# A change to a kernel

A Trainium2 kernel in raw Bass. Each change is traced through the code before it is run; then its result is given, and at the end why.

## The inputs

From the reference program:

~~~python
kernel_name = 'mk_gnn_ffn_d2_gnn_r8_f85f87'
~~~

The reference program's inputs, by name, type and shape:

~~~text
x: float32 [6250, 256]
src: int32 [200000]
dst: int32 [200000]
L0_gnn_W: float32 [256, 8, 32]
L0_gnn_att_src: float32 [8, 32]
L0_gnn_att_dst: float32 [8, 32]
L0_gnn_bias: float32 [256]
L0_ffn_gamma: float32 [256]
L0_ffn_beta: float32 [256]
L0_ffn_Wr: float32 [256, 8]
L0_ffn_br: float32 [8]
L0_ffn_W1: float32 [8, 256, 512]
L0_ffn_b1: float32 [8, 512]
L0_ffn_W2: float32 [8, 512, 256]
L0_ffn_b2: float32 [8, 256]
L1_gnn_W_f: float32 [128, 256]
L1_gnn_W_b: float32 [128, 256]
L1_gnn_bias_param: float32 [256]
L1_ffn_gate_w: float32 [256, 8]
L1_ffn_gate_b: float32 [8]
L1_ffn_w1: float32 [8, 256, 1024]
L1_ffn_b1: float32 [8, 1024]
L1_ffn_w2: float32 [8, 1024, 256]
L1_ffn_b2: float32 [8, 256]
~~~

## The kernel

This version passes the check below. Parts that the changes do not touch are left out, as marked.

~~~python
from contextlib import ExitStack
import concourse.bass as bass
from concourse import mybir
F32 = mybir.dt.float32
BF16 = mybir.dt.bfloat16
I32 = mybir.dt.int32
ALU = mybir.AluOpType
ACT = mybir.ActivationFunctionType
AX = mybir.AxisListType
P = 128
EPS = 1e-5
NEG_BIG = -1.0e38
CH = 16
ZCOLS = 1024
SUB = 2
STEPS = 8
TILES = STEPS * SUB
TOK1 = 256
# ... lines 19 to 24 stand in the diff
FAR_SRC = 64 * P
class Shapes:
    def __init__(self, x, src, gat_W, w1, w2):
        self.N, self.D = x.shape
        self.E = src.shape[0]
        self.H = gat_W.shape[1]
        self.HD = gat_W.shape[2]
        self.NT = -(-self.N // P)
# ... lines 33 to 38 left out
        self.W = self.H * self.HW + 1
        self.G1 = (2 * self.N + self.NX1 * (TOK1 - 1)) // TOK1
# ... lines 41 to 43 left out
        self.BG = -(-(self.BLOCKS + 1) // P)
        self.PARTS = -(-self.E // P)
        self.PG = -(-self.PARTS // P)
        self.BATCH = -(-(self.BLOCKS + self.NT) // STEPS)
# ... lines 48 to 54 left out
class Core:
    def __init__(self, nc, ctx):
        self.nc, self.ctx = nc, ctx
        self.used = []
    def sem(self, name):
        self.used.append(self.nc.alloc_semaphore(name))
        return self.used[-1]
# ... lines 62 to 65 left out
    def sems(self, name, n):
        return [self.sem(f"{name}_{j}") for j in range(n)]
    def sb(self, ctx, name, shape, dt=F32):
        return ctx.enter_context(self.nc.sbuf_tensor(name, shape, dt))
    def ps(self, ctx, name, shape, dt=F32):
        return ctx.enter_context(self.nc.psum_tensor(name, shape, dt))
    def dram(self, name, shape, dt=F32):
        return self.nc.dram_tensor(name, shape, dt, kind="Internal").ap()
class Chain:
    def __init__(self, eng, sem, start=0):
        self.eng, self.sem, self.n = eng, sem, start
# ... lines 77 to 79 left out
    def link(self, ins):
        self.mark(ins)
        self.eng.wait_ge(self.sem, self.n)
    def join(self):
        self.eng.wait_ge(self.sem, self.n)
class RoundTable:
    def __init__(self, nc, engine, row, depth, lag, top):
        self.nc, self.engine, self.row, self.depth, self.lag, self.top = nc, engine, row, depth, lag, top
# ... lines 88 to 97 left out
def staged(eng, steps, stages, depth, tables=()):
    def tick(i, j):
        for s, stage in stages:
            back, slot = (0, j - s) if j >= s else (1, j - s + depth)
            if not isinstance(i, int):
                stage(i - back, slot, i * depth + (j - s), False)
            elif 0 <= i * depth + j - s < steps:
                stage(i - back, slot, i * depth + j - s, i == back)
    def fetch(i):
        for table in tables:
            table.fetch(i)
    rounds = steps // depth
    for i in range(2):
        fetch(i)
        for j in range(depth):
            tick(i, j)
    with eng.Fori(2, rounds) as i:
        fetch(i)
        for j in range(depth):
            tick(i, j)
    if any(lag for lag, _ in stages):
        fetch(rounds)
    for j in range(max(lag for lag, _ in stages)):
        tick(rounds, j)
def rows_of(dram, S):
    full = dram[0:(S.NT - 1) * P, :].rearrange("(i p) d -> p i d", p=P)
    tail = dram[(S.NT - 1) * P:S.N, :]
    return full, tail
def setup(k, S, ins, C, pj):
    nc = k.nc
    ld = k.sem("weights_loaded")
    io = k.sem("iota_written")
# ... lines 130 to 203 left out
def project_nodes(k, S, C, tag, x_res, rhs, n_out, out_sb, xn_all=None, affine=None, zeroed=(), xn_rows=None, final=None):
# ... lines 205 to 217 left out
    with ExitStack() as ctx:
        zf = k.sb(ctx, f"{tag}_slot_zeros", [P, ZCOLS]) if zeroed else None
        st = k.sb(ctx, f"{tag}_stats", [P, GROUP, 6])
# ... lines 221 to 227 left out
        po = k.ps(ctx, f"{tag}_po", [P, 2, 512])
# ... lines 229 to 353 left out
class Projection:
    FIRST = 4
    def __init__(self, k, S, C, T, ctx, x, x_dram):
        self.nc, self.S, self.C, self.T, self.x, self.x_dram = k.nc, S, C, T, x, x_dram
# ... lines 358 to 369 left out
        self.st = k.sb(ctx, "x_stats", [P, S.NT, 6])
# ... lines 371 to 374 left out
        S = self.S
# ... lines 376 to 378 left out
        self.rest = k.sb(ctx, "terms_rest", [P, GROUP, S.H])
        self.pt = k.ps(ctx, "x_T_ps", [P, 2, 512])
        self.po = k.ps(ctx, "gat_products_ps", [P, 2, 512])
    def pad(self, pool):
        pool.memset(self.x[:, self.S.NT - 1, :], 0.0).then_inc(self.xl, 1)
    def load(self, act):
        S = self.S
        act.wait_ge(self.xl, 1)
        full, tail = rows_of(self.x_dram, S)
        for g in range(S.NT // GROUP):
            hi = min((g + 1) * GROUP, S.NT - 1)
            act.dma_start(self.x[:, g * GROUP:hi, :], full[:, g * GROUP:hi, :]).then_inc(self.xl, 16)
        act.dma_start(self.x[0:S.TAIL, S.NT - 1, :], tail).then_inc(self.xl, 16)
    def half(self, n):
        cut = self.FIRST * GROUP
        return (0, cut) if n == 0 else (cut, self.S.NT)
    def statistics(self, dve, n):
        lo, hi = self.half(n)
# ... lines 397 to 401 left out
        dve.nop(nofuse=True)
        for t in range(lo, hi):
            dve.bn_aggr(self.mv[:, t, :], self.st[:, t, :]).then_inc(self.ls, 1)
    def root(self, act, n):
        lo, hi = self.half(n)
        act.wait_ge(self.ls, 2 * hi)
        self.nc.scalar.activation(self.sd[:, lo:hi], self.mv[:, lo:hi, 1], ACT.Sqrt, bias=self.C.eps[:, 0:1]).then_inc(self.rt, 1)
    def scales(self, dve, n):
        lo, hi = self.half(n)
        dve.wait_ge(self.rt, n + 1)
        dve.reciprocal(self.rs[:, lo:hi], self.sd[:, lo:hi]).then_inc(self.rc, 1)
# ... lines 413 to 438 left out
    def copy(self, act, g):
# ... lines 440 to 445 left out
        for t in range(first, first + GROUP):
# ... lines 447 to 449 left out
            self.nc.scalar.copy(self.pr[:, t, :], self.po[:, t % 2, 0:self.n_out]).then_inc(self.ev, 1)
    def terms(self, dve, g):
        S = self.S
# ... lines 453 to 459 left out
        dve.memset(self.pr[:, at, S.W - 1:S.W], 1.0).then_inc(self.tm, 1)
# ... lines 461 to 463 left out
    def store(self, sp, g):
        S = self.S
        a, b = g * GROUP, (g + 1) * GROUP
        sp.wait_ge(self.tm, g + 1)
        sp.dma_start(self.T.h[a * P:b * P, :].rearrange("(i p) d -> p i d", p=P), self.pr[:, a:b, 0:S.W]).then_inc(self.hs, 16)
    def stored(self, sp):
        sp.wait_ge(self.hs, 16 * (self.S.NT // GROUP))
def edge_lists(k, S, ins, T, pj):
    nc = k.nc
    BG = S.BG
    full = S.E // (BLK * P)
    rest = S.BLOCKS - 1 - full * P
    tail = S.E - (S.BLOCKS - 1) * BLK
    assert full == BG - 1 and 0 < rest < P - 1 and 0 < tail < BLK
    pd = k.sem("edge_pads_written")
    ld = k.sem("edge_lists_loaded")
    ch = k.sem("edge_lists_chain")
    st = k.sem("edge_lists_stored")
    with ExitStack() as ctx:
# ... lines 483 to 485 left out
        low = k.sb(ctx, "src_low", [P, BG, BLK])
        val = k.sb(ctx, "edge_code", [P, BG, BLK])
        sf = k.sb(ctx, "src_float", [P, BG, BLK])
        df = k.sb(ctx, "dst_float", [P, BG, BLK])
        fs = k.sb(ctx, "starts_flag", [P, BG, BLK])
# ... lines 491 to 496 stand in the diff
        own = slice(1, 1 + BLK)
        def cells(first, pitch, parts, groups):
            return bass.AP(tensor=dst.tensor, offset=first, ap=[[pitch, parts], [P * BLK, groups], [1, 1]])
        @block.gpsimd
        def _(pool):
# ... lines 502 to 507 stand in the diff
            (si[0:rest, full, :], src[at:at + rest * BLK].rearrange("(p e) -> p e", e=BLK)),
            (di[0:rest, full, own], dst[at:at + rest * BLK].rearrange("(p e) -> p e", e=BLK)),
            (si[rest:rest + 1, full, 0:tail], src[S.E - tail:S.E].rearrange("(p e) -> p e", p=1)),
            (di[rest:rest + 1, full, 1:1 + tail], dst[S.E - tail:S.E].rearrange("(p e) -> p e", p=1)),
            (di[1:P, 0:full, 0:1], cells(BLK - 1, BLK, P - 1, full)),
# ... lines 513 to 518 left out
        def _(sp):
            sp.wait_ge(pd, 3)
            for out, data in loads:
                sp.dma_start(out, data, allow_slow_non_contiguous=True).then_inc(ld, 16)
            def rows(dram, a):
# ... lines 524 to 539 stand in the diff
            def flat(t):
                return t[:, :, :].rearrange("p g e -> p (g e)")
            dve.wait_ge(pd, 3)
            dve.wait_ge(ld, 16 * len(loads))
# ... lines 544 to 561 left out
        def _(act):
            pj.root(act, 0)
# ... lines 564 to 576 stand in the diff
        self.cr = k.sem("codes_local")
# ... lines 578 to 599 stand in the diff
        def put(n, s, row, sem):
            sp.wait_ge(self.tc, n + 1)
            sp.nop(nofuse=True)
            sp.dma_start(self.T.codes[bass.ds(s, 1), :, :].rearrange("a p c -> p (a c)"), row).then_inc(sem, 16)
# ... lines 604 to 608 left out
    def stored(self, sp):
        for m in range(2):
            sp.wait_ge(self.cs[m], 16 * (self.S.G1 // 2))
        sp.wait_ge(self.xs, 16 * self.rest)
    def gather(self, pool, t):
        def take(s, out, sem):
            pool.indirect_dma_start(
                out=out.rearrange("p a e -> p (a e)"), out_offset=None, in_=self.T.gnn[:, :],
                in_offset=bass.IndirectOffsetOnAxis(ap=self.C.vpart[:, s:s + 1], axis=0)).then_inc(sem, 16)
        if t >= 2:
            pool.wait_ge(self.tp, self.order(t - 2) + 1)
# ... lines 620 to 644 stand in the diff
            for x in self.rest_at(t):
                s = self.S.G1 + x
                dve.wait_ge(self.xg, 16 * self.rest)
# ... lines 648 to 660 stand in the diff
            if not isinstance(n, int) or n >= 1:
                pe.wait_ge(self.tc, n)
            for a in range(2):
# ... lines 664 to 672 stand in the diff
        return stage
    def copy(self, act):
        def stage(i, b, t, first):
            act.wait_ge(self.tp, self.order(t) + 1)
            if not isinstance(t, int) or t >= 2:
                act.wait_ge(self.cs[b], i * 16)
            self.nc.scalar.copy(self.row[:, b, :], self.pt[:, 0:2 * P]).then_inc(self.tc, 1)
            for x in self.rest_at(t):
# ... lines 681 to 694 stand in the diff
    PB, PG, W = S.PARTS, S.PG, S.NT
    ld = k.sem("block_ends_loaded")
    ul = k.sem("part_ends_loaded")
    pd = k.sem("part_pads_written")
    zr = k.sem("zeros_written")
    ch = k.sem("tables_chain")
    io = k.sem("tables_iota")
# ... lines 702 to 714 left out
    sg = k.sems("step_rows_gathered", SG)
# ... lines 716 to 720 left out
    with ExitStack() as ctx:
# ... lines 722 to 736 left out
        sb = k.sb(ctx, "step_block", [P, SG])
# ... lines 738 to 746 left out
        pc = k.sb(ctx, "part_units_summed", [P, PG])
# ... lines 748 to 762 left out
        half = -(-NB // 2)
# ... lines 764 to 766 left out
        def ends_of(first, n, out):
            rows, rest = n // PG, n % PG
            lo = -(-max(-first, 0) // P)
# ... lines 770 to 837 left out
        def _(dve):
# ... lines 839 to 915 left out
            dve.nop(nofuse=True).then_inc(bi, 1)
# ... lines 917 to 929 left out
        def _(pe):
            pj.multiply(pe, 0)
            pe.wait_ge(ut, 1)
            pe.matmul(pg[:, A_OFF:A_OFF + 1], C.upper[:, :], pc[:, PG - 1:PG], start=True, stop=True).then_inc(uo, 1)
            pe.wait_ge(rr, 1)
            for n in range(4):
# ... lines 936 to 938 left out
                pe.matmul(pw[:, n % 2, 0:hi - lo], C.ones[0:1, :], row[:, a, lo:hi], start=True, stop=True).then_inc(bp, 1)
# ... lines 940 to 949 left out
            steps = us_r[:, :, :].rearrange("p s c -> p (s c)")
# ... lines 951 to 953 left out
            pe.matmul(pg[:, A_COL:A_COL + 2 * NQ], C.ones[:, :], steps, start=True, stop=True).then_inc(uc, 1)
# ... lines 955 to 971 left out
def gat_edges(k, S, C, T, acc):
    nc = k.nc
    H, HD, HW, W, NT = S.H, S.HD, S.HW, S.W, S.NT
    NB = S.BATCH
    RING = 4
    FEATS = W - 1
    TH = TILES * H
    PIECES = 3
    BANKS = 4
    PART = TILES // 4
    CHAIN = 9
    io = k.sem("gat_iota")
    cn = k.sem("gat_constants_ready")
    wt = k.sem("gat_windows_loaded")
    li = k.sems("gat_sources_loaded", RING)
    lg = k.sems("gat_flags_loaded", RING)
    lt = k.sems("gat_targets_loaded", 2)
    ga = k.sems("gat_rows_gathered", RING)
# ... lines 990 to 1004 left out
    ex = k.sem("gat_numerators_ready")
    ms = k.sem("gat_messages_ready")
    rp = k.sem("gat_rescale_ready")
    rs = k.sem("gat_window_rescaled")
# ... lines 1009 to 1014 stand in the diff
        fl = k.sb(ctx, "gat_flags", [TH, RING, 2, P])
        lst = k.sb(ctx, "gat_least", [H, RING, 2, TILES])
        loc = k.sb(ctx, "gat_targets", [P, 2, TILES * P], BF16)
        g = k.sb(ctx, "gat_rows", [P, RING, TILES, W])
        oT = k.sb(ctx, "gat_onehot_T", [P, TILES, P], BF16)
# ... lines 1020 to 1031 left out
        car = k.sb(ctx, "gat_carries", [TH, 2])
        junk = k.sb(ctx, "gat_junk", [TH, 2, TILES])
        u = k.sb(ctx, "gat_src_terms", [P, TH])
        v = k.sb(ctx, "gat_dst_terms", [P, TILES, H])
# ... lines 1036 to 1044 stand in the diff
        block = ctx.enter_context(nc.Block())
        A_TOT, A_CAR, A_PREV, A_RES = 0, 2 * TILES, 4 * TILES, 4 * TILES + H
        def until(eng, sem, value):
            if not isinstance(value, int) or value > 0:
                eng.wait_ge(sem, value)
# ... lines 1050 to 1063 left out
        def _(sp):
            sp.dma_start(tab[:, :], T.window.rearrange("(b k) -> b k", b=1)).then_inc(wt, 16)
            def turn(n):
                sp.wait_ge(ot, n + 1)
                sp.nop(nofuse=True)
                until(sp, oc, n)
                sp.nop(nofuse=True)
                sp.dma_start_transpose(ob[:, :, :], oT[:, :, :].rearrange("p t e -> p (t e)")).then_inc(tr, 16)
            def slot(n, i, a):
                b = a % RING
# ... lines 1074 to 1079 stand in the diff
                sp.dma_start(idx[:, b, :], C.sources[:, :, :, :].rearrange("p j k t -> p (j k t)")[:, bass.ds(n * TILES, TILES)]).then_inc(li[b], 16)
                if a >= RING:
                    sp.wait_ge(mx, n - (RING - 1))
                    sp.nop(nofuse=True)
# ... lines 1084 to 1086 left out
                sp.dma_start(lst[:, b, :, :], T.least[:, bass.ds(n * TILES, TILES)].partition_broadcast(H)).then_inc(lg[b], 16)
# ... lines 1088 to 1094 left out
        def _(pool):
            pool.iota(sel_i[:, :], pattern=[[H, TILES]], base=0, channel_multiplier=-1).then_inc(io, 1)
            def slot(n, i, a):
# ... lines 1098 to 1100 left out
                if a >= RING:
                    pool.wait_ge(sc, n * STEPS - STEPS * (RING - 1))
                    pool.nop(nofuse=True)
                for t in range(TILES):
                    pool.indirect_dma_start(
                        out=g[:, b, t, :], out_offset=None, in_=T.h[:, :],
                        in_offset=bass.IndirectOffsetOnAxis(ap=idx[:, b, t:t + 1], axis=0)).then_inc(ga[b], 16)
            rounds(pool, slot, 0)
        @block.scalar
        def _(act):
            act.wait_ge(cn, 7)
            def src_terms(k, i, a):
                b = a % RING
                act.wait_ge(ga[b], i * (16 * TILES) + 16 * TILES)
                nc.scalar.copy(u[:, :].rearrange("p (t h) -> p t h", h=H),
                               g[:, b, :, 0:FEATS].rearrange("p t (h c) -> p t h c", c=HW)[:, :, :, HD]).then_inc(us, 1)
            def numerators(k, a):
# ... lines 1118 to 1122 left out
                nc.scalar.activation(f[:, a % 2, :], q[0:1, TH:TH + H], ACT.Exp).then_inc(ex, 1)
# ... lines 1124 to 1131 left out
            def onehots(n, a):
                b = a % RING
                if a >= RING:
                    act.wait_ge(sc, n * STEPS - STEPS * (RING - 1))
                act.wait_ge(tr, n * 16 + 16)
                nc.scalar.copy(o[:, b, :, :], ob[:, :, :]).then_inc(oc, 1)
# ... lines 1138 to 1147 left out
        def _(dve):
            dve.wait_ge(io, 1)
            dve.tensor_copy(run[:, 0, 0:TILES], sel_i[:, :]).then_inc(cn, 1)
            dve.memset(cb[:, :, :, :], NEG_BIG).then_inc(cn, 1)
            dve.memset(z[:, :], 0.0).then_inc(cn, 1)
# ... lines 1153 to 1158 stand in the diff
            dve.tensor_scalar(run[:, 1, 0:TILES], run[:, 0, 0:TILES], -float(H), None, ALU.is_gt).then_inc(cn, 1)
            dve.wait_ge(cn, 9)
            dve.tensor_tensor(tsel[:, :], tsel[:, :], run[:, 1, 0:TILES], ALU.mult).then_inc(cn, 1)
            dve.wait_ge(cn, 10)
            dve.tensor_reduce(esel[:, :], C.ident[:, :].rearrange("p (t h) -> p h t", h=H), AX.X, ALU.add).then_inc(cn, 1)
            dve.wait_ge(wt, 16)
# ... lines 1165 to 1170 stand in the diff
                dve.wait_ge(xt, k + 1)
                dve.tensor_tensor_scan(run[:, 0, :], fl[:, b, 0, :], pX, NEG_BIG, ALU.add, ALU.max).then_inc(ch, 1)
# ... lines 1173 to 1201 left out
            def exponents(k, a):
# ... lines 1203 to 1206 left out
                dve.tensor_tensor(z[:, 0:TH], u[:, :], v[:, :, :].rearrange("p t h -> p (t h)"), ALU.add).then_inc(ch, 1)
                dve.tensor_tensor(z[:, TH:2 * TH], pM, v[:, :, :].rearrange("p t h -> p (t h)"), ALU.add).then_inc(ch, 1)
                dve.tensor_tensor(z[0:1, 2 * TH:], pH[0:1, A_PREV:A_PREV + H], v[0:1, 0, :], ALU.add).then_inc(ch, 1)
# ... lines 1210 to 1215 left out
                dve.tensor_tensor(q[0:1, TH:], z[0:1, 2 * TH:], z[0:1, TH:TH + H], ALU.subtract).then_inc(eq, 1)
# ... lines 1217 to 1232 left out
            def add(j, s, w):
                dve.wait_ge(sc, j * STEPS + (s + 1))
                if s:
                    dve.wait_ge(ad, j * STEPS + s)
                else:
                    dve.wait_ge(rs, j + 1)
                dve.tensor_tensor(window(w), window(w), po[:, s % BANKS, 0:W], ALU.add).then_inc(ad, 1)
            def slot(n, i, a):
                chain, now, tail = 1 <= a <= NB, 2 <= a <= NB + 1, 3 <= a <= NB + 2
                h = STEPS // 2
                if now and tail:
                    w = windows(mybir.EngineType.DVE, (n - 3) * STEPS + h, STEPS)
                elif now:
# ... lines 1246 to 1251 stand in the diff
                    for s in (h, h + 1):
                        add(n - 3, s, w[s - h])
                if now:
# ... lines 1255 to 1272 left out
                    exponents(n - 1, a - 1)
                if now:
# ... lines 1275 to 1280 stand in the diff
            pe.transpose(pXM[0:H, 0, :], esel[:, :], C.ident[:, :]).then_inc(cn, 1)
            pe.wait_ge(cn, 13)
# ... lines 1283 to 1310 left out
            def scatter(j, a, s):
# ... lines 1312 to 1315 left out
                    pe.wait_ge(oc, j + 1)
                until(pe, ad, j * STEPS + (s + 1 - BANKS))
                for t in range(SUB):
# ... lines 1319 to 1324 stand in the diff
                for t in range(TILES):
                    last = pe.matmul(pV[:, t, :, :].rearrange("p s h -> p (s h)"), oT[:, t, :],
                                     C.adst[:, bass.ds(w[t // SUB], 1), :].rearrange("p a h -> p (a h)"),
                                     start=True, stop=True)
                last.then_inc(pv, 1)
            def slot(n, i, a):
                chain, now, tail = 1 <= a <= NB, 2 <= a <= NB + 1, 3 <= a <= NB + 2
                h = STEPS // 2
                if a < NB:
                    w = windows(mybir.EngineType.PE, n * STEPS, STEPS)
                if now:
# ... lines 1336 to 1341 stand in the diff
                if chain:
                    move_totals(n - 1)
                if now:
# ... lines 1345 to 1358 left out
class AttentionRows:
    def __init__(self, k, S, C, T, ctx, acc, x_res, xn, x_dram):
        self.nc, self.S, self.C, self.acc, self.x_res, self.xn, self.x_dram = k.nc, S, C, acc, x_res, xn, x_dram
        self.y1 = T.y1
        self.groups = S.NT // GROUP
        self.feats = S.W - 1
        self.pm = k.sem("residual_pad_clear")
        self.xl = k.sems("residual_x_loaded", self.groups)
# ... lines 1367 to 1375 left out
    def load(self, sp):
        full, tail = rows_of(self.x_dram, self.S)
        sp.wait_ge(self.pm, 1)
        for g in range(self.groups):
            a, b = g * GROUP, min((g + 1) * GROUP, self.S.NT - 1)
            sp.dma_start(self.xn[:, a:b, :], full[:, a:b, :]).then_inc(self.xl[g], 16)
        sp.dma_start(self.xn[0:self.S.TAIL, self.S.NT - 1, :], tail).then_inc(self.xl[self.groups - 1], 16)
        sp.wait_ge(self.zm, 1)
        self.filled = zero_fill(sp, [self.y1[0:2 * self.S.ROWS, :], *self.more], self.zf, self.zs)
    def loaded(self, sp):
        sp.wait_ge(self.zs, self.filled)
    def turn(self, pe, g):
        pass
    def add(self, pool):
        S = self.S
        pool.memset(self.xn[:, S.NT - 1, :], 0.0).then_inc(self.pm, 1)
        pool.memset(self.zf[:, :], 0.0).then_inc(self.zm, 1)
        for g in range(self.groups):
            pool.wait_ge(self.ym, g + 1)
            y = self.y[:, g % 2, :, :]
            pool.tensor_tensor(y, y, self.C.gat_bias[:, :].unsqueeze(1).to_broadcast([P, GROUP, S.D]), ALU.add).then_inc(self.yb, 1)
    def divide(self, dve, g):
        S = self.S
# ... lines 1399 to 1408 left out
        dve.tensor_tensor(self.y[:, g % 2, :, :].rearrange("p n (h d) -> p n h d", h=S.H), heads[:, at, :, 0:S.HD],
                          self.den[:, at, :].unsqueeze(3).to_broadcast([P, GROUP, S.H, S.HD]), ALU.mult).then_inc(self.ym, 1)
    def make(self, dve, g):
# ... lines 1412 to 1417 left out
        dve.wait_ge(self.xl[g], 32 if g == self.groups - 1 else 16)
# ... lines 1419 to 1421 left out
def rows_and_logits(k, S, C, tag, front, x_res, rhs, n_out, logits, xn, xn_rows, affine):
    nc = k.nc
    NG = S.NT // GROUP
# ... lines 1425 to 1433 left out
    with ExitStack() as ctx:
        st = k.sb(ctx, f"{tag}_stats", [P, S.NT, 6])
# ... lines 1436 to 1440 left out
        po = k.ps(ctx, f"{tag}_po", [P, 2, 512])
# ... lines 1442 to 1480 left out
        def _(act):
# ... lines 1482 to 1488 left out
            def turned(t):
                act.wait_ge(tp, t + 1)
                data = pt[:, t % 2, 0:2 * P].rearrange("p (c n) -> p c n", c=2)
# ... lines 1492 to 1542 left out
def combine_and_split(k, S, C, T, weight, rows, x_res, z, zb3):
    nc = k.nc
    NG, W = S.NT // GROUP, S.D
# ... lines 1546 to 1559 left out
    pc = k.sem("pieces_copied")
# ... lines 1561 to 1563 left out
    with ExitStack() as ctx:
        deg = k.sb(ctx, "degree_root", [P, 2, S.NT])
        y = k.sb(ctx, "mid_taken", [P, 2, 2, GROUP, W])
        st = k.sb(ctx, "mid_stats", [P, GROUP, 6])
# ... lines 1568 to 1575 left out
        po = k.ps(ctx, "mid_products_ps", [P, 2, 512])
# ... lines 1577 to 1582 left out
        def _(sp):
            def load(g):
                if g >= 2:
                    sp.wait_ge(xa, 2 * (g - 1))
                for n in range(2):
                    own = rows[n * S.ROWS:(n + 1) * S.ROWS, :].rearrange("(i p) d -> p i d", p=P)
                    sp.dma_start(y[:, g % 2, n, :, :], own[:, at(g), :]).then_inc(gt[g], 16)
# ... lines 1590 to 1608 left out
        def _(act):
# ... lines 1610 to 1622 left out
            def products(g):
                turned(g * GROUP)
                for t in tiles(g):
# ... lines 1626 to 1628 left out
                    for a in range(2):
                        half = slice(a * P, (a + 1) * P)
                        last = nc.scalar.activation(z[:, t, half], po[:, t % 2, half], ACT.Copy, scale=C.dinv[:, a, t:t + 1])
                    last.then_inc(ev, 1)
            def piece(g, n):
                if n:
                    act.wait_ge(rr, 2 * g + n)
                    data = r[:, :, :]
                else:
# ... lines 1638 to 1640 left out
                    data = z[:, at(g), :]
# ... lines 1642 to 1661 left out
        def _(dve):
# ... lines 1663 to 1686 left out
            def residual(g):
                steps = 2 * GROUP + 1
                dve.wait_ge(ev, (g + 1) * GROUP)
                for t in tiles(g):
                    for a in range(2):
                        half = slice(a * P, (a + 1) * P)
# ... lines 1693 to 1697 left out
            def rest(g, n):
# ... lines 1699 to 1702 left out
                data = z[:, at(g), :] if n == 1 else r[:, :, :]
# ... lines 1704 to 1739 left out
def gnn_dense(k, S, C, T, z, x_res, zb3, acc):
    nc = k.nc
    NT, NQ, NC = S.NT, S.SUPER, CHUNKS
    SLOTS = 4
# ... lines 1744 to 1747 left out
    HITS = 2
    PAIRS = CHUNK * DUO // HITS
    PARTS = 2 * NT // GROUP
# ... lines 1751 to 1759 left out
    io = k.sem("dense_iota")
    cl = k.sems("codes_loaded", SLOTS)
# ... lines 1762 to 1772 left out
    with ExitStack() as ctx:
# ... lines 1774 to 1786 left out
        py = k.ps(ctx, "back_ps", [P, 2, 512])
# ... lines 1788 to 1790 left out
        def until(eng, sem, value):
            if not isinstance(value, int) or value > 0:
                eng.wait_ge(sem, value)
# ... lines 1794 to 1806 left out
        def _(sp):
            def load(q):
                if q >= SLOTS:
                    sp.wait_ge(oh, NC // DUO * (q - SLOTS + 1))
                sp.dma_start(ct[:, q % SLOTS, :, :].rearrange("p a u -> p (a u)"), T.codes[q, :, :])\
                  .then_inc(cl[q % SLOTS], 16)
            def turn(q):
                sp.wait_ge(ae, NC * (q + 1))
                if q:
                    sp.wait_ge(te, 16 * q)
                if q >= SLOTS:
                    sp.wait_ge(yf, PARTS * ((q - SLOTS) // 2 + 1))
                sp.dma_start_transpose(AV[:, q % SLOTS, :].rearrange("p (h n) -> p h n", h=NT),
                                       AT[:, q % 2, :, :].rearrange("p h v -> p (h v)")).then_inc(te, 16)
# ... lines 1821 to 1837 left out
        def _(dve):
# ... lines 1839 to 1844 left out
            def onehots(q, r, k, c):
                n = c // DUO % SLOTS
                if c == 0:
                    dve.wait_ge(cl[k % SLOTS], r * 16 + 16)
                until(dve, bu, q * NC + (c + DUO - DUO * SLOTS))
                at = slice(CHUNK * c, CHUNK * (c + DUO))
                for out, w, a in ((ol, P, 1), (oj, NT, 0)):
                    shape = [P, PAIRS, w, HITS]
                    last = dve.tensor_tensor(out[:, n, :, :, :],
                                             ct[:, k % SLOTS, a, at].rearrange("p (u t) -> p u t", t=HITS).unsqueeze(2)
                                             .to_broadcast(shape),
                                             io_b[:, 0:w, :].unsqueeze(1).to_broadcast(shape), ALU.is_equal)
                last.then_inc(oh, 1)
# ... lines 1858 to 1877 left out
            def sums(q, k, c):
                if c == MERGE and 2 <= k <= NQ + 1:
                    add_back(q, k)
                if 3 <= k <= NQ + 2:
                    for g in front_done[c]:
                        add_front(q, k, g)
                if c == NC - 1 and 1 <= k <= NQ:
                    sum_back(q, k)
# ... lines 1886 to 1961 left out
def gnn_finish(k, S, C, T, z, acc, x_res):
    nc = k.nc
    NT = S.NT
# ... lines 1965 to 1971 left out
    with ExitStack() as ctx:
# ... lines 1973 to 1991 left out
        def _(dve):
            for n, (a, b) in enumerate(parts):
                shape = [P, b - a, P]
# ... lines 1995 to 2014 left out
class Final:
    OPS = 6
    def __init__(self, k, S, T, ctx, out, tiles):
        self.S, self.T, self.out = S, T, out
# ... lines 2019 to 2023 left out
    def keep(self, sp, x_res):
        S = self.S
        sp.dma_start(self.T.x.rearrange("(i p) d -> p i d", p=P), x_res).then_inc(self.xs, 16)
        full, tail = rows_of(self.out, S)
        sp.dma_start(full, x_res[:, 0:S.NT - 1, :]).then_inc(self.os, 16)
        sp.dma_start(tail, x_res[0:S.TAIL, S.NT - 1, :]).then_inc(self.os, 16)
# ... lines 2030 to 2033 left out
        NT = self.S.NT
# ... lines 2035 to 2038 left out
    def tiles(self, k, ctx, Q):
        D = self.S.D
# ... lines 2041 to 2047 left out
        self.cl = k.sb(ctx, "out_clamped", [P, D])
# ... lines 2049 to 2073 left out
    def outs(self, dve, i, b, t, product, bias, rows, made, ready):
# ... lines 2075 to 2097 left out
def route(k, S, C, tag, tok, logits, bias, choices, n_exp, capacity, src_of, dst_of, weight, gtab, final=None):
    nc = k.nc
    NT, X = S.NT, n_exp
    groups = S.G1 if capacity is None else S.G2
# ... lines 2102 to 2106 left out
    io = k.sem(f"{tag}_route_iota")
# ... lines 2108 to 2110 left out
    RING = 4
    with ExitStack() as ctx:
# ... lines 2113 to 2116 left out
        both = k.sb(ctx, f"{tag}_both", [P, NT, X])
# ... lines 2118 to 2134 left out
        hi = k.sb(ctx, f"{tag}_slot_tile", [P, choices, NT])
        lo = k.sb(ctx, f"{tag}_slot_lane", [P, choices, NT])
# ... lines 2137 to 2279 left out
def experts(k, S, C, tag, tok, groups, F, func, xn, y, src_of, dst_of, w1, b1, w2, b2, expert_of, tables, affine=None, final=None):
# ... lines 2281 to 2283 left out
    D = S.D
# ... lines 2285 to 2293 left out
    with ExitStack() as ctx:
# ... lines 2295 to 2304 left out
        py = k.ps(ctx, f"{tag}_out_ps", [P, 2, 512])
        side = DenseTables(k, S, C, tables, ctx) if tables is not None else None
# ... lines 2307 to 2311 left out
        def _(sp):
            def load(i, b, t, first):
                e = expert_of(sp, t)
                if not first:
                    sp.wait_ge(yc, (t - 1) * Q)
                    sp.nop(nofuse=True)
                sp.dma_start(w1s[:, b, :, :], w1[bass.ds(e, 1), :, :].rearrange("a (c p) f -> p (a c) f", p=P)).then_inc(wl[b], 16)
                sp.dma_start(b1s[:, b, :], b1[bass.ds(e, 1), :].rearrange("a (p c) -> p (a c)", p=P)).then_inc(wl[b], 16)
                sp.dma_start(w2s[:, b, :, :], w2[bass.ds(e, 1), :, :].rearrange("a (p c) d -> p (a c) d", p=P)).then_inc(wl[b], 16)
                sp.dma_start(b2s[:, b, :], b2[bass.ds(e, 1), :].rearrange("a d -> (a d)").partition_broadcast(P)).then_inc(wl[b], 16)
# ... lines 2322 to 2327 left out
        def _(pool):
            def take(t):
                if t >= 2:
                    pool.wait_ge(tp, 2 * (t - 1))
                for q in range(Q):
                    pool.indirect_dma_start(
                        out=xr[:, t % 2, q, :], out_offset=None, in_=xn[:, :],
                        in_offset=bass.IndirectOffsetOnAxis(ap=src_of[:, t * Q + q:t * Q + q + 1], axis=0)).then_inc(xl[t % 2], 16)
# ... lines 2336 to 2352 left out
            for b in range(2):
                pool.wait_ge(ys[b], 16 * Q * (groups // 2))
        @block.tensor
        def _(pe):
            def turn(i, b, t, first):
                pe.wait_ge(xl[b], i * (16 * Q) + 16 * Q)
                if not (first and b == 0):
                    pe.wait_ge(tc, t * 2)
                for c in range(2):
                    for q in range(Q):
                        last = pe.transpose(px[:, c, q * P:(q + 1) * P], xr[:, b, q, c * P:(c + 1) * P], C.ident[:, :])
                    last.then_inc(tp, 1)
            def hidden(i, b, t, first):
# ... lines 2366 to 2374 left out
            def outs(i, b, t, first):
# ... lines 2376 to 2381 left out
                                         start=f == 0, stop=f == FC - 1)
                    last.then_inc(yp, 1)
# ... lines 2384 to 2391 stand in the diff
                for f in range(FC):
                    act.wait_ge(hp, t * FC + (f + 1))
                    if f == 0 and not (first and b == 0):
                        act.wait_ge(yp, t * Q)
                    nc.scalar.activation(hT[:, f, :], ph[:, f % 2, 0:tok], func, bias=b1s[:, b, f:f + 1]).then_inc(hc, 1)
# ... lines 2397 to 2403 stand in the diff
            def turned(i, b, t, first):
                for c in range(2):
# ... lines 2406 to 2413 left out
            def outs(i, b, t, first):
# ... lines 2415 to 2422 left out
            if final is not None:
                dve.memset(final.lim[:, :], 0.0)
# ... lines 2425 to 2434 stand in the diff
    S = Shapes(ins["x"], ins["src"], ins["L0_gnn_W"], ins["L0_ffn_W1"], ins["L1_ffn_w1"])
    NT, D, H = S.NT, S.D, S.H
    with ExitStack() as top:
        k = Core(nc, top)
        C, T = Namespace(), Namespace()
        C.ident = k.sb(top, "ident", [P, P])
        C.ones = k.sb(top, "ones", [P, P])
        C.iota = k.sb(top, "iota", [P, P])
        C.upper = k.sb(top, "upper", [P, P])
        C.lower = k.sb(top, "lower", [P, P])
        C.wiota = k.sb(top, "wiota", [P, NT])
        C.eps = k.sb(top, "eps", [P, 1])
        C.one = k.sb(top, "one", [P, 1])
        C.waug = k.sb(top, "w_aug", [P, 2, D + 2 * H])
        C.wfb = k.sb(top, "w_fb", [P, 2, D])
        C.wr = k.sb(top, "w_router", [P, 2, S.NX1])
        C.wg = k.sb(top, "w_gate", [P, 2, S.NX2])
        C.br = k.sb(top, "b_router", [P, S.NX1])
        C.bg = k.sb(top, "b_gate", [P, S.NX2])
        C.gat_bias = k.sb(top, "gat_bias", [P, D])
        C.gnn_bias = k.sb(top, "gnn_bias", [P, D])
        C.gamma = k.sb(top, "gamma", [P, 2])
        C.beta = k.sb(top, "beta", [P, 2])
        C.eps2 = k.sb(top, "eps_squared", [P, 1])
        C.in_deg = k.sb(top, "in_deg", [P, NT])
        C.out_deg = k.sb(top, "out_deg", [P, NT])
        C.dinv = k.sb(top, "inv_root_degrees", [P, 2, NT])
        C.vnode = k.sb(top, "vrow_nodes", [P, S.SUPER], I32)
        C.vlocal = k.sb(top, "vrow_local", [P, S.SUPER])
        C.vpart = k.sb(top, "vrow_part", [P, S.SUPER], I32)
        C.vcode = k.sb(top, "vrow_node_code", [P, S.SUPER])
        C.swin = k.sb(top, "super_window", [1, S.SUPER], I32)
        T.h = k.dram("h_rows", [NT * P, S.W])
        T.x = k.dram("residual_rows", [NT * P, D])
        T.zf3 = k.dram("zf_piece_rows", [NT * P, 3 * P], BF16)
        T.gnn = k.dram("gnn_part_rows", [S.BG * P * SUB, 2 * P])
        T.gat = k.dram("gat_block_rows", [S.BG * P, 4 * BLK])
        T.local = k.dram("gat_step_targets", [S.SG * P, BLK], BF16)
# ... lines 2473 to 2480 stand in the diff
        T.y1 = k.dram("moe1_rows_out", [2 * S.ROWS + S.G1 * TOK1, D])
        T.weight = k.dram("token_weights", [S.ROWS, 1])
        wide = k.sb(top, "x_res_wide", [P, NT * S.W])
        acc = wide[:, :].rearrange("p (n c) -> p n c", c=S.W)
# ... lines 2485 to 2496 left out
        def moe(weight, tag, tok, rhs, bias, choices, X, capacity, affine, groups, F, func, y, w, tables, zeroed, out=None):
# ... lines 2498 to 2539 left out
def kernel(**inputs):
# ... lines 2541 to 2549 left out
    shape = inputs["x"].shape
# ... lines 2551 to 2554 left out
~~~

## The check

Each version is built for the chip and then run in the instruction-level simulator with its race detector on. The run must end, and the outputs must be finite and agree with the reference within bounds. A version can fail by a data race, a semaphore race, a deadlock, NaN or inf, wrong values, a read of memory that it has not written, or a refusal by the build. The simulator fills memory that was never written with NaN and refuses most reads of bytes that still belong to an earlier tile.

## Change 1, to the kernel above

~~~diff
--- before.py
+++ after.py
@@ -19,6 +19,7 @@
 TOK2 = 512
 GROUP = 7
 BLK = 256
+SPREAD = 8
 CHUNK = 8
 CHUNKS = P // CHUNK
 FAR_DST = -1000000
@@ -491,6 +492,10 @@
         fe = k.sb(ctx, "ends_flag", [P, BG, BLK])
         hi = k.sb(ctx, "src_hi", [P, BG * BLK], BF16)
         lo = k.sb(ctx, "src_lo", [P, BG * BLK], BF16)
+        bulk, wrap = full * BLK, BLK // SPREAD
+        assert bulk % CH == 0 and wrap % CH == 0 and (rest + 1) * SPREAD < P and bulk + wrap < S.BATCH * CH
+        void = k.sb(ctx, "src_void", [P, 2, S.BATCH * CH - bulk], BF16)
+        vd = k.sem("src_void_written")
         block = ctx.enter_context(nc.Block())
         src, dst = ins["src"], ins["dst"]
         at = full * P * BLK
@@ -502,6 +507,7 @@
             pool.memset(si[:, full, :], FAR_SRC).then_inc(pd, 1)
             pool.memset(di[:, full, :], FAR_DST).then_inc(pd, 1)
             pool.memset(di[0:1, 0, 0:1], -1).then_inc(pd, 1)
+            pool.memset(void[:, :, :], float(P)).then_inc(vd, 1)
         loads = [
             (si[:, 0:full, :], src[0:at].rearrange("(g p e) -> p g e", p=P, e=BLK)),
             (di[:, 0:full, own], dst[0:at].rearrange("(g p e) -> p g e", p=P, e=BLK)),
@@ -524,16 +530,24 @@
                 return dram.rearrange("(g p) c -> p g c", p=P)[:, :, a * BLK:(a + 1) * BLK]
             def halves(a):
                 return T.gnn.rearrange("(g p t) (a e) -> p g t a e", p=P, t=SUB, a=2)[:, :, :, a, :]
+            def wrapped(a):
+                return T.halves[0:(rest + 1) * SPREAD, a, bulk:bulk + wrap].rearrange("(r q) e -> r q e", q=SPREAD)
             def split(t):
                 return t[:, :, :].rearrange("p g (t e) -> p g t e", t=SUB)
             stores = [(4, rows(T.gat, 0), sf[:, :, :]), (5, rows(T.gat, 1), df[:, :, :]),
-                      (7, T.hi[:, :], hi[:, :]), (7, T.lo[:, :], lo[:, :]),
+                      *[(7, T.halves[:, a, 0:bulk], data[:, 0:bulk]) for a, data in enumerate((hi, lo))],
+                      *[(7, wrapped(a), data[0:rest + 1, bulk:bulk + BLK].rearrange("r (q e) -> r q e", q=SPREAD))
+                        for a, data in enumerate((hi, lo))],
                       (10, rows(T.gat, 2), fs[:, :, :]), (10, rows(T.gat, 3), fe[:, :, :]),
                       *[(10, halves(a)[:, :, t, :], split(data)[:, :, t, :]) for a, data in enumerate((val, low)) for t in range(SUB)]]
+            sp.wait_ge(vd, 1)
+            lane = (rest + 1) * SPREAD
+            sp.dma_start(T.halves[lane:P, :, bulk:bulk + wrap], void[lane:P, :, 0:wrap]).then_inc(st, 16)
+            sp.dma_start(T.halves[:, :, bulk + wrap:S.BATCH * CH], void[:, :, wrap:]).then_inc(st, 16)
             for n, out, data in stores:
                 sp.wait_ge(ch, n)
                 sp.dma_start(out, data).then_inc(st, 16)
-            sp.wait_ge(st, 16 * len(stores))
+            sp.wait_ge(st, 16 * (len(stores) + 2))
         @block.vector
         def _(dve):
             c = Chain(dve, ch)
@@ -564,13 +578,8 @@
 class DenseTables:
     def __init__(self, k, S, C, T, ctx):
         self.nc, self.S, self.C, self.T = k.nc, S, C, T
-        self.steps = S.BG * BLK // CH
         self.rest = S.SUPER - S.G1
-        assert self.steps == 2 * S.G1 and S.G1 % 2 == 0 and self.rest > 0
-        self.ld = k.sem("count_lists_loaded")
-        self.tb = k.sem("count_table_ready")
-        self.co = k.sem("count_onehots_ready")
-        self.cu = k.sem("count_onehots_used")
+        assert S.G1 % 2 == 0 and self.rest > 0
         self.rg = k.sems("part_rows_gathered", 2)
         self.xg = k.sem("rest_rows_gathered")
         self.xs = k.sem("rest_codes_stored")
@@ -578,22 +587,13 @@
         self.tp = k.sem("codes_turned")
         self.tc = k.sem("codes_copied")
         self.cs = k.sems("codes_stored", 2)
-        self.hi = k.sb(ctx, "count_hi", [P, S.BG * BLK], BF16)
-        self.lo = k.sb(ctx, "count_lo", [P, S.BG * BLK], BF16)
-        self.io = k.sb(ctx, "count_iota", [P, P, 2], BF16)
-        self.ohl = k.sb(ctx, "count_onehot_lo", [P, 2, CH // 2, P, 2], BF16)
-        self.ohh = k.sb(ctx, "count_onehot_hi", [P, 2, CH // 2, S.NT, 2], BF16)
         self.vr = k.sb(ctx, "part_rows", [P, 2, 2, P])
         self.vx = k.sb(ctx, "rest_rows", [P, self.rest, 2, P])
         self.row = k.sb(ctx, "codes_out", [P, 2, 2 * P], BF16)
         self.rx = k.sb(ctx, "rest_codes_out", [P, self.rest, 2 * P], BF16)
-        self.pd = k.ps(ctx, "source_counts_ps", [P, 512])
         self.pt = k.ps(ctx, "codes_ps", [P, 512])
     def order(self, t):
         return t if isinstance(t, int) and t < 2 else t + self.rest
-    def load(self, act):
-        act.dma_start(self.hi[:, :], self.T.hi[:, :]).then_inc(self.ld, 16)
-        act.dma_start(self.lo[:, :], self.T.lo[:, :]).then_inc(self.ld, 16)
     def rest_at(self, t):
         return range(self.rest) if isinstance(t, int) and t == 1 else ()
     def store(self, sp):
@@ -620,25 +620,8 @@
         take(t, self.vr[:, t % 2, :, :], self.rg[t % 2])
         for x in self.rest_at(t):
             take(self.S.G1 + x, self.vx[:, x, :, :], self.xg)
-    def table(self, dve):
-        dve.tensor_copy(self.io[:, :, :], self.C.iota[:, :].unsqueeze(2).to_broadcast([P, P, 2])).then_inc(self.tb, 1)
-        dve.wait_ge(self.tb, 1)
-    def onehots(self, dve, n, j):
-        if not isinstance(n, int) or n >= 2:
-            dve.wait_ge(self.cu, n - 1)
-        elif n == 0:
-            dve.wait_ge(self.ld, 32)
-        for out, data, w in ((self.ohl, self.lo, P), (self.ohh, self.hi, self.S.NT)):
-            shape = [P, CH // 2, w, 2]
-            last = dve.tensor_tensor(out[:, j, :, :, :],
-                                     data[:, bass.ds(n * CH, CH)].rearrange("p (u t) -> p u t", t=2).unsqueeze(2).to_broadcast(shape),
-                                     self.io[:, 0:w, :].unsqueeze(1).to_broadcast(shape), ALU.is_equal)
-        last.then_inc(self.co, 1)
     def compare(self, dve):
         def stage(i, b, t, first):
-            if not isinstance(t, int) or t >= 1:
-                for j in range(2):
-                    self.onehots(dve, t * 2 + (j - 2), j)
             dve.wait_ge(self.rg[b], i * 16 + 16)
             dve.tensor_scalar(self.vr[:, b, 0, :], self.vr[:, b, 0, :], self.C.vcode[:, bass.ds(t, 1)], None,
                               ALU.subtract).then_inc(self.cr, 1)
@@ -648,13 +631,6 @@
                 dve.tensor_scalar(self.vx[:, x, 0, :], self.vx[:, x, 0, :], self.C.vcode[:, s:s + 1], None,
                                   ALU.subtract).then_inc(self.cr, 1)
         return stage
-    def sums(self, pe, n, j):
-        pe.wait_ge(self.co, n + 1)
-        for c in range(CH):
-            last = pe.matmul(self.pd[:, 0:self.S.NT], self.ohl[:, j, c // 2, :, c % 2], self.ohh[:, j, c // 2, :, c % 2],
-                             start=isinstance(n, int) and n == 0 and c == 0,
-                             stop=isinstance(n, int) and n == self.steps - 1 and c == CH - 1)
-        last.then_inc(self.cu, 1)
     def turn(self, pe):
         def turned(n, rows):
             pe.wait_ge(self.cr, n + 1)
@@ -664,9 +640,6 @@
                 last = pe.transpose(self.pt[:, a * P:(a + 1) * P], rows[:, a, :], self.C.ident[:, :])
             last.then_inc(self.tp, 1)
         def stage(i, b, t, first):
-            if not isinstance(t, int) or t >= 1:
-                for j in range(2):
-                    self.sums(pe, t * 2 + (j - 2), j)
             turned(self.order(t), self.vr[:, b, :, :])
             for x in self.rest_at(t):
                 turned(2 + x, self.vx[:, x, :, :])
@@ -681,14 +654,6 @@
                 act.wait_ge(self.tp, 3 + x)
                 self.nc.scalar.copy(self.rx[:, x, :], self.pt[:, 0:2 * P]).then_inc(self.tc, 1)
         return stage
-    def last(self, dve, pe):
-        for eng, step in ((dve, self.onehots), (pe, self.sums)):
-            if eng is not None:
-                for j in range(2):
-                    step(eng, self.steps - 2 + j, j)
-    def keep(self, dve):
-        dve.wait_ge(self.cu, self.steps)
-        dve.tensor_scalar(self.C.in_deg[:, :], self.pd[:, 0:self.S.NT], 1.0, None, ALU.add)
 def edge_tables(k, S, C, ins, T, pj):
     nc = k.nc
     NB, NQ, SG = S.BLOCKS, S.SUPER, S.SG
@@ -1009,6 +974,9 @@
     sc = k.sem("gat_step_summed")
     ad = k.sem("gat_step_added")
     ch = k.sem("gat_exponent_chain")
+    cl = k.sems("count_halves_loaded", 2)
+    co = k.sem("count_onehots_ready")
+    cu = k.sem("count_onehots_used")
     with ExitStack() as ctx:
         tab = k.sb(ctx, "gat_windows", [1, S.SG * P], I32)
         idx = k.sb(ctx, "gat_sources", [P, RING, TILES], I32)
@@ -1036,9 +1004,15 @@
         z = k.sb(ctx, "gat_sums", [P, 2 * TH + H])
         q = k.sb(ctx, "gat_exponents", [P, TH + H])
         f = k.sb(ctx, "gat_factors", [1, 2, H])
+        hl = k.sb(ctx, "count_halves", [P, 2, 2, CH], BF16)
+        iob = k.sb(ctx, "count_iota", [P, P, 2], BF16)
+        ohl = k.sb(ctx, "count_onehot_lo", [P, CH // 2, P, 2], BF16)
+        ohh = k.sb(ctx, "count_onehot_hi", [P, CH // 2, NT, 2], BF16)
         pXM = k.ps(ctx, "gat_turned_ps", [P, 2, P])
         pX, pM = pXM[:, 0, :], pXM[:, 1, :]
-        pW = k.ps(ctx, "gat_numerators_ps", [P, TILES, H])
+        pWC = k.ps(ctx, "gat_numerators_ps", [P, 512])
+        pW = pWC[:, 0:TH].rearrange("p (t h) -> p t h", h=H)
+        pc = pWC[:, TH:TH + NT]
         pV = k.ps(ctx, "gat_dst_terms_ps", [P, TILES, PIECES, H])
         pH = k.ps(ctx, "gat_small_ps", [P, 512])
         po = k.ps(ctx, "gat_sum_ps", [P, BANKS, 512])
@@ -1074,6 +1048,10 @@
                 if a >= NB:
                     turn(n - 2)
                     return
+                if a >= 2:
+                    sp.wait_ge(co, n)
+                    sp.nop(nofuse=True)
+                sp.dma_start(hl[:, a % 2, :, :], T.halves[:, :, bass.ds(n * CH, CH)]).then_inc(cl[a % 2], 16)
                 if a >= RING:
                     sp.wait_ge(ga[b], i * (16 * TILES))
                     sp.nop(nofuse=True)
@@ -1153,6 +1131,7 @@
             dve.memset(q[:, :], 0.0).then_inc(cn, 1)
             dve.memset(minus[:, :], -1.0).then_inc(cn, 1)
             dve.tensor_scalar(nodes[:, :], C.wiota[:, 0:1], -1.0, None, ALU.mult).then_inc(cn, 1)
+            dve.tensor_copy(iob[:, :, :], C.iota[:, :].unsqueeze(2).to_broadcast([P, P, 2])).then_inc(co, 1)
             dve.memset(acc[:, :, :], 0.0).then_inc(cn, 1)
             dve.wait_ge(cn, 7)
             dve.tensor_scalar(tsel[:, :], run[:, 0, 0:TILES], 0.0, None, ALU.is_le).then_inc(cn, 1)
@@ -1165,6 +1144,18 @@
             dve.wait_ge(cn, 12)
             dve.tensor_copy(eselT[:, :], pXM[0:H, 0, :]).then_inc(cn, 1)
             dve.wait_ge(cn, 13)
+            def count_onehots(n, i, a):
+                dve.wait_ge(cl[a % 2], (i * 2 + a % RING // 2) * 16 + 16)
+                if a:
+                    dve.wait_ge(cu, n)
+                else:
+                    dve.wait_ge(co, 1)
+                for out, half, w in ((ohl, 1, P), (ohh, 0, NT)):
+                    shape = [P, CH // 2, w, 2]
+                    last = dve.tensor_tensor(out[:, :, :, :],
+                                             hl[:, a % 2, half, :].rearrange("p (u t) -> p u t", t=2).unsqueeze(2).to_broadcast(shape),
+                                             iob[:, 0:w, :].unsqueeze(1).to_broadcast(shape), ALU.is_equal)
+                last.then_inc(co, 1)
             def totals(k, i, a):
                 b = a % RING
                 dve.wait_ge(lg[b], i * 32 + 32)
@@ -1246,6 +1237,8 @@
                     w = [None] * h + list(windows(mybir.EngineType.DVE, (n - 2) * STEPS, h))
                 elif tail:
                     w = windows(mybir.EngineType.DVE, (n - 3) * STEPS + h, h)
+                if a < NB:
+                    count_onehots(n, i, a)
                 if chain:
                     totals(n - 1, i - (1 if a % RING == 0 else 0), a - 1)
                 if tail:
@@ -1275,6 +1268,8 @@
                     for s in (2, 3):
                         add(n - 2, s, w[h + s])
             rounds(dve, slot, 3)
+            dve.wait_ge(cu, NB)
+            dve.tensor_scalar(C.in_deg[:, :], pc, 1.0, None, ALU.add)
         @block.tensor
         def _(pe):
             pe.wait_ge(cn, 11)
@@ -1319,6 +1314,12 @@
                     last = pe.matmul(po[:, s % BANKS, 0:W], o[:, b, s * SUB + t, :], g[:, b, s * SUB + t, :],
                                      start=t == 0, stop=t == SUB - 1)
                 last.then_inc(sc, 1)
+            def counts(n, a):
+                pe.wait_ge(co, n + 2)
+                for c in range(CH):
+                    last = pe.matmul(pc, ohl[:, c // 2, :, c % 2], ohh[:, c // 2, :, c % 2],
+                                     start=a == 0 and c == 0, stop=a == NB - 1 and c == CH - 1)
+                last.then_inc(cu, 1)
             def dst_terms(n, w):
                 pe.wait_ge(ot, n + 1)
                 until(pe, vr, n)
@@ -1336,6 +1337,8 @@
                     factors(n - 2, a - 2)
                 if chain:
                     turn_terms(n - 1)
+                if a < NB:
+                    counts(n, a)
                 if tail:
                     for s in (h + 2, h + 3):
                         scatter(n - 3, a - 3, s)
@@ -2384,8 +2387,7 @@
             if side is None:
                 staged(pe, groups, [(1, hidden), (0, turn), (1, outs)], 2)
             else:
-                staged(pe, groups, [(1, hidden), (0, turn), (1, outs), (1, side.turn(pe))], 2)
-                side.last(None, pe)
+                staged(pe, groups, [(1, hidden), (1, side.turn(pe)), (0, turn), (1, outs)], 2)
         @block.scalar
         def _(act):
             def hidden(i, b, t, first):
@@ -2397,7 +2399,6 @@
             if side is None:
                 staged(act, groups, [(0, hidden)], 2)
             else:
-                side.load(act)
                 staged(act, groups, [(1, side.copy(act)), (0, hidden)], 2)
         @block.vector
         def _(dve):
@@ -2425,10 +2426,7 @@
             if side is None:
                 staged(dve, groups, [(0, turned), (1, outs)], 2)
             else:
-                side.table(dve)
                 staged(dve, groups, [(0, turned), (1, outs), (0, side.compare(dve))], 2)
-                side.last(dve, None)
-                side.keep(dve)
 class Namespace:
     pass
 def gnn_moe_kernel(nc, ins, out):
@@ -2473,8 +2471,7 @@
         T.flags = k.dram("gat_tile_flags", [S.SG * P * SUB, 2 * P])
         T.least = k.dram("gat_tile_least", [2, S.SG * P * SUB])
         T.window = k.dram("gat_step_windows", [S.SG * P], I32)
-        T.hi = k.dram("source_his", [P, S.BG * BLK], BF16)
-        T.lo = k.dram("source_los", [P, S.BG * BLK], BF16)
+        T.halves = k.dram("source_halves", [P, 2, S.BATCH * CH], BF16)
         T.steps = k.dram("unit_steps", [(S.SUPER + 1) * P, 2])
         T.codes = k.dram("unit_codes", [S.SUPER, P, 2 * P], BF16)
         T.xn = k.dram("normal_rows", [S.ROWS, D])
~~~

### Trace

1. Hunks in order.
- `SPREAD = 8` is added.
- `edge_lists`: SBUF `void`, semaphore `vd`, an assert, and a Pool memset of `void` to 128.0. `T.hi`/`T.lo` stores become four stores into `T.halves`, plus two `void` stores; the `st` wait now counts `len(stores) + 2` DMAs.
- `DenseTables`: semaphores `ld`, `tb`, `co`, `cu`, the count buffers, PSUM `pd` and `load`, `table`, `onehots`, `sums`, `last`, `keep` are removed.
- `gat_edges`: semaphores `cl[2]`, `co`, `cu`; SBUF `hl`, `iob`, `ohl`, `ohh`; `pW` becomes columns 0:TH of the `[P, 512]` tensor `pWC`, and `pc` is columns TH:TH+NT of it.
- SP loads `hl`; DVE writes `iob`, runs `count_onehots`, finally writes `C.in_deg`; PE runs `counts`.
- `experts`: PE stage order changes; side calls dropped.
- DRAM `T.halves` `[P, 2, BATCH*CH]` replaces `T.hi`, `T.lo`.

2. Shapes. `C.ident.rearrange("p (t h) -> p h t", h=H)` and `pX = pXM[:, 0, :]` scanned with `fl[TH, ...]` give TH = 128, so H = 8. `FAR_SRC = 64 * P` suggests NT ≤ 64, so `pc` covers columns 128 to at most 192 of 512 fp32. PSUM banks: `pXM` 1, `pWC` 1, `pV` 16·3·8·4 = 1536 B so 1, `pH` 1, `po` 4: eight. `pWC` is exactly 2048 B, one bank, so `pW` and `pc` share it on all four quadrants.

3. Is every byte of `T.halves` written once? Columns 0:bulk, all partitions: `data[:, 0:bulk]`. Columns bulk:bulk+32, partitions 0:lane: `wrapped(a)`, source `[rest+1, 8, 32]`, destination `[(rest+1)*8, 32]` split as `r q e`; shapes agree. Same columns, partitions lane:P: first `void` store. Columns bulk+32 to the end: second `void` store, width `BATCH*CH - bulk - wrap` on both sides. The four regions are disjoint and cover the tensor. `void` is read after `sp.wait_ge(vd, 1)`, and the closing wait counts `len(stores) + 2` DMAs. Value 128.0 matches no iota entry 0..127, so the padding counts zero.

4. Does SP overwrite `hl` too early? `co` is 1 after `iob`, and n+2 after `count_onehots(n)`. Load n ≥ 2 waits `co >= n`, which holds once onehots n−2+... checked by numbers: load 2 overwrites slot 0, last read by onehots 0, which brings `co` to 2; the wait is 2. Load 3 waits 3, onehots 1. Load NB−1 waits NB−1, onehots NB−3, same slot. Each wait names the last reader of its slot.

5. `cl` counts. With i the round of four and a % 4 = 0, 1, 2, 3 in round 0: waits 16 on `cl[0]`, 16 on `cl[1]`, 32 on `cl[0]`, 32 on `cl[1]`. Round 1: 48, 48, 64, 64. Only one load per slot is in flight, since load n+2 is held by `co >= n+2`, which follows the DVE wait on load n. The body of `rounds` is left out; `i` is used as in `ga[b], i * (16 * TILES)`.

6. Single-buffered `ohl`, `ohh`. Onehots n waits `cu >= n`, the last matmul of counts n−1; MATMULs complete in program order per the Trainium skill, "TensorE: Matmul & The Clock Gate", so all 16 reads are done. Counts n waits `co >= n+2`. The increment sits on the `ohh` instruction, which follows the `ohl` one on DVE's FIFO queue. For n = 0, `co >= 1` covers `iob`. No cycle: onehots n needs counts n−1 of PE slot n−1, which precedes everything PE slot n needs from DVE.

7. Does the count sum survive in its bank? `start=a == 0 and c == 0` is set only on the very first matmul; the group stays open from slot 0 to slot NB−1. `pW` is a PSUM tensor named for the numerators, produced once per batch. The lines that write it are left out. What is printed: every per-batch PE result here uses `start=True` (`dst_terms`, `scatter` at `t == 0`) or a transpose, and a per-batch result in a reused region must overwrite. The Trainium skill, "PSUM — Partial Sum Buffer", states that a first-in-group matmul clears the written-bits of the whole 2 KiB bank on the quadrants it writes, and that a second such matmul makes an open group's next matmul overwrite its partial sum, without error. If PE writes `pW` so, each batch's write wipes the bits of `pc`, and on a chip `C.in_deg` keeps only the batches after the last wipe: finite, wrong degrees. If ACT or DVE writes `pW` (for instance the Exp in `numerators`, lines 1118 to 1122, left out), the bits stay and this closes. ACT's `numerators` applies Exp to `q[0:1, TH:TH + H]` in its printed line, and `q` is `[P, TH + H]`, which points to `q[:, 0:TH]` going through Exp into a `[P, TILES, H]` tensor, the shape of `pW`; the writer is likelier ACT, though not printed.

8. Is the shared bank guarded between engines? `counts(n)` writes `pc` after one wait only, `pe.wait_ge(co, n + 2)`. That orders it after onehots n, which DVE issues at the head of slot n, before `totals(n - 1)` and `exponents(n - 1)`. Take n = 2: counts 2 may start once onehots 2 is done. ACT `numerators(k)` follows `exponents(k)` through `eq`; DVE ran `exponents(0)` near the end of slot 1, so ACT's numerators for batch 0 runs about when DVE enters slot 2. On PE, `factors(n - 2)` precedes `counts(n)`; its waits are left out, and a wait on `ex` there would order the ACT write of batch n−2 before counts n. The reader of `pW`, the messages step signalled by `ms` under `if now:` later in the same slot, comes after onehots n on DVE. Nothing printed makes that reader wait on `cu >= n+1`, and counts n waits on neither `ms` nor `ex`. The diff adds no `cu` wait other than in `count_onehots` and at the end. The same page states that two engines in one bank × quadrant collide even on disjoint columns. Indirect order is possible: `move_totals(n - 1)` follows `counts(n)` on PE, and DVE's chain waits for it in slot n. Whether the `pW` read and ACT's write of batch n−1 lie behind that wait is in left-out lines. The placement of `counts` ahead of `move_totals` makes that order plausible: `exponents(n - 1)` reads `pH[A_PREV]`, a PE result of the chain after `move_totals`, so numerators n−1 follows counts n; and onehots n+1 follows the slot-n reads on DVE. The open access is the read for batch n−2 in slot n, plus numerators n−1 against counts n+1, covered if `factors(n - 1)` waits on `ex`, which its use of `f` requires.

9. Final read. `dve.wait_ge(cu, NB)` precedes the read of `pc`; one PSUM input, fp32. `C.in_deg` is now written earlier than before, in its own block.

10. `experts` reorder. PE tick: hidden(t−1), side.turn(t−1), turn(t), outs(t−1). Side turn needs `cr` from DVE `compare(t-1)`, the end of DVE tick t−1, which needs only PE tick t−1 items, and `tc` from ACT `copy(t-2)`, already issued. ACT `copy(t-1)` precedes hidden(t), and PE delivers side.turn(t−1) before its hidden(t). No cycle. The removed waits guarded only removed buffers.

11. Space. New SBUF per partition in `gat_edges`: `ohl` 4096 B, `ohh` ≤ 2048 B, `iob` 512 B, `hl` 128 B; the total cannot be formed.

12. Weighing. Stores, semaphore counts and the reorder close. The risk is the bank shared by `pW` and `pc`. A wipe of the written-bits (wrong values on a chip) needs a PE writer of `pW`, which the printed lines make less likely. An unordered access to that bank is closed for ACT by the `f` dependence of `factors` and the `pH` dependence of `exponents`; the riskiest access is the slot-n read of `pW` against `counts(n)`, which sits behind `totals(n - 1)` and two `add` calls and probably behind the wait for `move_totals(n - 1)`, issued after `counts(n)`. No printed line shows a certain fault, so a pass is forecast, with a bank race next.

Verdict before the run: it passes the check (chance of passing: 57 in 100).

### Result

The version failed with a data race.

~~~text
PsumBankConflict: PSUM bank conflict (core 0): DVE READ(gat_numerators_ps) and the earlier PE WRITE(gat_numerators_ps) both use PSUM bank 1, partitions 0-31, and nothing orders them: the earlier instruction is PE instruction #313 and engine DVE is only synchronized with PE instructions through #297.
Prior Instruction I-3807 :  PE Matmult out=[dt.float32@gat_numerators_ps_set+128:[[512, 128], [1, 49]]] in=[dt.bfloat16@count_onehot_hi_set+687:[[784, 128], [2, 49]], dt.bfloat16@count_onehot_lo_set+1793:[[2048, 128], [2, 128]]] start_tensor_calc=False stop_tensor_calc=False tile_size=(128, 128) tile_position=(0, 0)  update:S[count_onehots_used]++1
Current Instruction I-2356 : DVE TensorTensor wait:S[gat_numerators_ready]>=1 out=[dt.float32@gat_rows_set:[[16960, 128], [265, 4], [33, 8], [1, 32]]] in=[dt.float32@gat_rows_set:[[16960, 128], [265, 4], [33, 8], [1, 32]], dt.float32@gat_numerators_ps_set:[[512, 128], [1, 32], [0, 32]]] op=AluOpType.mult  update:S[gat_messages_ready]++1
~~~

## Trying a fix

Step 8 found it. PE #313 is the last `counts` matmul (offsets 1793 and 687: c = 15), likely of `counts(2)`; its sixteen begin at #298. DVE's numerators read knows PE through #297. DVE must wait for `cu`, placed after `totals`, before the read.

~~~diff
--- before.py
+++ after.py
@@ -1245,4 +1245,6 @@
                     for s in (h, h + 1):
                         add(n - 3, s, w[s - h])
+                if chain and a < NB:
+                    dve.wait_ge(cu, n + 1)
                 if now:
                     messages(n - 2, a - 2, 0)
~~~

The wait puts `counts(n)` before the numerators read and before `exponents(n - 1)`, hence before ACT's next write; `counts(n + 1)` follows the read through `co`. No cycle appears: PE reaches `counts(n)` right after `turn_terms(n - 1)`, which `totals` already awaits. No space is added. What remains rests on left-out lines: whether `factors` waits on `ex`, keeping ACT's write ahead of the next counts, and whether a later fault was hidden. Chance of passing: 77 in 100.

The patched version stopped with an error in the simulator.

~~~text
RuntimeError: Attempt to read from psum tensor gat_numerators_ps but that data is in the middle of an accumulation group. 
~~~

### A second try, on top of the first

The race of the first try is no longer reported; a second fault that it hid now shows. The message names no instruction, so that the refused read is the final read of `pc` is likely, not printed. `counts` sets `stop` only at `a == NB - 1` and `c == CH - 1`, and `rounds` passes `a` from 0 to 7 where `counts` is called, never `NB - 1`, so from slot 0 its group stays open in the bank of `pWC` and is still open when `pc` is read at the end. The change set this off with a `stop` condition that `rounds` never meets; the eight banks are taken. The patch therefore gives each batch a closed group: sixteen matmuls from `start` to `stop`, then a DVE addition into `C.in_deg` before the numerators read.

~~~diff
--- before.py
+++ after.py
@@ -1245,6 +1245,10 @@
                     for s in (h, h + 1):
                         add(n - 3, s, w[s - h])
-                if chain and a < NB:
+                if a < NB:
                     dve.wait_ge(cu, n + 1)
+                    if a:
+                        dve.tensor_tensor(C.in_deg[:, :], C.in_deg[:, :], pc, ALU.add)
+                    else:
+                        dve.tensor_scalar(C.in_deg[:, :], pc, 1.0, None, ALU.add)
                 if now:
                     messages(n - 2, a - 2, 0)
@@ -1271,6 +1275,4 @@
                         add(n - 2, s, w[h + s])
             rounds(dve, slot, 3)
-            dve.wait_ge(cu, NB)
-            dve.tensor_scalar(C.in_deg[:, :], pc, 1.0, None, ALU.add)
         @block.tensor
         def _(pe):
@@ -1321,5 +1323,5 @@
                 for c in range(CH):
                     last = pe.matmul(pc, ohl[:, c // 2, :, c % 2], ohh[:, c // 2, :, c % 2],
-                                     start=a == 0 and c == 0, stop=a == NB - 1 and c == CH - 1)
+                                     start=c == 0, stop=c == CH - 1)
                 last.then_inc(cu, 1)
             def dst_terms(n, w):
~~~

Each group is closed before `cu` lets DVE read, and `counts(n + 1)` waits through `co` for a one-hot that follows the addition. The same chain, `co` to PE to `cu`, orders one addition before the next, so `C.in_deg` needs no new semaphore. Clearing the bank's bits leaves data intact. The risks are a left-out writer or reader of the bank, ACT's order through `factors`, and a checker that wants a direct wait between additions. Chance of passing: 77 in 100.

The patched version passed the check.

The run of the first try no longer reports the race, and the run of the second passes with each count group closed. The patch cures both faults in the simulator; the patched version was not run on a chip. Which read was refused was a guess and stays unsettled. The patch gives up the sum kept in PSUM for one DVE addition per batch, and holds the numerators read behind `counts(n)`. The `cu` wait in `count_onehots` is now redundant.

## Why change 1 failed

The rule that decides the race is in the Trainium skill, "PSUM — Partial Sum Buffer": two engines in one bank × quadrant at the same time collide even on disjoint columns. Before the change the same read was safe because no count matmul wrote that bank.

The second fault is the simulator's rule: PSUM data inside an open accumulation group may not be read. By the same page, hardware allows a synchronised read of a partial sum there. The closed groups therefore answer the simulator's rule, and no fault that the page gives for a chip.

On a chip (not run), an overlap would raise status 1004 and could return wrong reads.

The trace in hindsight. Step 8 found the pair: "Nothing printed makes that reader wait on `cu >= n+1`". Step 12 named it the riskiest access but still forecast a pass, placing the read "behind `totals(n - 1)` and two `add` calls and probably behind the wait for `move_totals(n - 1)`". The last clause assumed an unprinted wait, and the message refutes it: DVE knew PE only through #297, while `move_totals(n - 1)` is issued after `counts(n)`.

The other two give no cover. `totals` prints two waits: one on `lg[b]`, met by loads, and `dve.wait_ge(xt, k + 1)`, likely met by `turn_terms`, which PE issues before `counts`. The adds sit under `tail`, false at a = 2. A new writer in a bank that another engine reads, with no printed wait that orders the two, called for a forecast of failure.

Step 2's bound holds: NT is 49. Step 7 saw that "the group stays open from slot 0 to slot NB−1", but weighed only wiped written-bits and missed that `stop` is never reached, since `rounds` never passes `NB - 1` as `a` to `counts`, so that the group is still open at the final read of `pc`. Its conditional fault was not reported by the runs. The wait on `gat_numerators_ready` makes ACT the likely writer of `pW`. In the patched version a wipe between batches could not lose earlier counts, since each group opens and closes within one `counts` call and the sum is kept in `C.in_deg`.

To carry over. When a change puts a new matmul output into spare columns of a PSUM bank that ScalarE or VectorE already uses, find a wait or a chain of waits that orders the new matmuls against every ScalarE or VectorE access to that bank on the same 32-partition quadrants, both those before and those after, starting with the first slots where guarded steps are skipped. A wait met by a PE instruction issued before the new matmuls does not put an access after them. Check also whether the new accumulation group's `stop` is really reached before its own columns are read: the simulator may refuse that read even when it is ordered.
